# A change to a kernel

A Trainium2 kernel in Tile. Each change is traced through the code before it is run; then its result is given, and at the end why.

## The inputs

The reference program's inputs, by name, type and shape:

~~~text
x: float32 [8, 112, 256]
ctx_1024: float32 [8, 375, 256]
g_xattn: float32 [2]
g_ffn: float32 [2]
L0_xattn_Wq: float32 [256, 256]
L0_xattn_Wkv: float32 [256, 512]
L0_xattn_Wp: float32 [256, 256]
L0_xattn_bp: float32 [256]
L0_xattn_ln_g: float32 [16]
L0_xattn_ln_b: float32 [16]
L0_ffn_weight: float32 [256, 256]
L0_ffn_aux_weight1: float32 [256, 256]
L0_ffn_aux_weight2: float32 [256, 256]
L0_ffn_bias: float32 [256]
L1_xattn_Wq1: float32 [256, 512]
L1_xattn_Wk1: float32 [256, 512]
L1_xattn_Wv1: float32 [256, 512]
L1_xattn_Wk2: float32 [256, 512]
L1_xattn_Wv2: float32 [256, 512]
L1_xattn_Wo: float32 [512, 256]
L1_xattn_bo: float32 [256]
L1_ffn_gate_w: float32 [8, 256]
L1_ffn_gate_up_proj: float32 [8, 2048, 256]
L1_ffn_down_proj: float32 [8, 256, 1024]
~~~

## The kernel

This version passes the check below.

~~~python
import math
from contextlib import ExitStack
import concourse.bass as bass
import concourse.tile as tile
from concourse import mybir
from concourse._compat import with_exitstack
F32 = mybir.dt.float32
F32R = mybir.dt.float32r
BF16 = mybir.dt.bfloat16
F16 = mybir.dt.float16
I32 = mybir.dt.int32
U32 = mybir.dt.uint32
AF = mybir.ActivationFunctionType
ALU = mybir.AluOpType
AX = mybir.AxisListType
PSUM = bass.MemoryType.PSUM
DRAM = bass.MemoryType.DRAM
B, T, S, D = 8, 112, 375, 256
NT = B * T
SC, NSC = 125, 3
TS = T + S
TSE = TS + 1
H0, D0 = 16, 16
H1, D1 = 8, 64
INNER = H1 * D1
E, IM = 8, 1024
CAP = 288
CT = 96
NOV = 5
ROWS = CAP + 128 * NOV
XW = D + 2
EPS = 1e-5
NST, NP, NK = 2, 9, 2
PREP0, SEC0 = -0.9, 1.2
LOG_PS = math.log(2.0 ** 15)
@with_exitstack
def tile_flamingo(ctx: ExitStack, tc: tile.TileContext, x, ctxT, g_x, g_f, wq, wkv, wp, bp, ln_g, ln_b,
                  f0T, f1T, f2, fb, wq1, wk1, wv1, wk2, wv2, wo, bo, gateT, gupT, dnT, cst, ids0, out):
    nc = tc.nc
    cp = ctx.enter_context(tc.tile_pool(name="cp", bufs=1))
    ps = ctx.enter_context(tc.tile_pool(name="ps", bufs=2, space=PSUM))
    dp = ctx.enter_context(tc.tile_pool(name="dp", bufs=1, space=DRAM))
    att = ExitStack()
    wk = ctx.enter_context(tc.tile_pool(name="wk", bufs=2))
    wp_ = att.enter_context(tc.tile_pool(name="wp", bufs=1))
    def mm(name, cols=512, dt=F32):
        return ps.tile([128, cols], dt, tag="mm", name=name, bufs=2)
    def mm3(o, ah, al, bh, bl, first, last):
        nc.tensor.matmul(o, ah, bh, start=first, stop=False)
        nc.tensor.matmul(o, ah, bl, start=False, stop=False)
        nc.tensor.matmul(o, al, bh, start=False, stop=last)
    def split(hi, lo, src, hi_eng=None, lo_eng=None):
        he, le = hi_eng or nc.scalar, lo_eng or nc.vector
        if he is nc.scalar:
            he.copy(hi, src)
        else:
            he.tensor_copy(hi, src)
        le.tensor_sub(lo, src, hi.bitcast(F32))
    NCST = cst.shape[1]
    cs = cp.tile([128, NCST], F32, name="cs")
    nc.sync.dma_start(out=cs, in_=cst)
    ident = cs[:, 0:128]
    iota8 = cs[:T, 240:248]
    erow = cs[:T, 248:256]
    tokid = cs[:T, 256:264]
    tri = cp.tile([T, T], BF16, name="tri")
    nc.gpsimd.tensor_copy(tri, cs[:T, 128:240])
    ones = cp.tile([T, T], BF16, name="ones")
    nc.vector.memset(ones, 1.0)
    half = cp.tile([128, 1], F32, name="half")
    nc.vector.memset(half, -0.5)
    def rows(src, n, name):
        t = cp.tile([128, n], F32, name=name)
        nc.sync.dma_start(out=t, in_=src.rearrange("(o n) -> o n", o=1).broadcast_to([128, n]))
        return t
    xt = {}
    def load_x(b):
        t = wk.tile([T, D], F32, tag="x", name=f"x{b}", bufs=3)
        nc.sync.dma_start(out=t, in_=x[b * T:(b + 1) * T, :])
        c = wk.tile([128, 2, S + 1], F32, tag="c", name=f"c{b}", bufs=1)
        nc.sync.dma_start(out=c, in_=ctxT[b].rearrange("(k p) s -> p k s", p=128))
        xt[b] = (t, c)
    load_x(0)
    gt = cp.tile([128, 4], F32, name="gt")
    nc.sync.dma_start(out=gt[:, 0:2], in_=g_x.rearrange("(o n) -> o n", o=1).broadcast_to([128, 2]))
    nc.sync.dma_start(out=gt[:, 2:4], in_=g_f.rearrange("(o n) -> o n", o=1).broadcast_to([128, 2]))
    nc.scalar.activation(gt, gt, AF.Tanh)
    tgx = [gt[:T, 0:1], gt[:T, 1:2]]
    tgf = [gt[:T, 2:3], gt[:T, 3:4]]
    lnc = cp.tile([128, 2], F32, name="lnc")
    for i, v in enumerate((ln_g, ln_b)):
        for j in range(8):
            nc.sync.dma_start(out=lnc[16 * j:16 * j + 16, i:i + 1], in_=v.rearrange("(n o) -> n o", o=1))
    def load_w(src, n, name, centre=0):
        kc = src.shape[0] // 128
        raw = wk.tile([128, 4 * TS], F32, tag="st", name=name + "r", bufs=NST)
        rv = raw[:, :kc * n].rearrange("p (k n) -> p k n", k=kc)
        nc.sync.dma_start(out=rv, in_=src.rearrange("(k p) n -> p k n", p=128))
        if centre:
            for k in range(kc):
                hv = rv[:, k, :centre].rearrange("p (h d) -> p h d", d=D0)
                sm = wk.tile([128, centre // D0], F32, tag="sm", name=f"{name}s{k}")
                nc.vector.tensor_reduce(sm, hv, AX.X, ALU.add)
                nc.vector.scalar_tensor_tensor(
                    hv, sm.unsqueeze(2).broadcast_to([128, centre // D0, D0]), -1.0 / D0, hv, ALU.mult, ALU.add)
        hi = wp_.tile([128, kc, n], F32R, name=name + "h")
        lo = wp_.tile([128, kc, n], F32R, name=name + "l")
        split(hi, lo, rv)
        return hi, lo
    Wq = load_w(wq, D, "wq", D)
    Wkv = load_w(wkv, 2 * D, "wkv", D)
    bpt = rows(bp, D, "bpt")
    bot = rows(bo, D, "bot")
    fbt = rows(fb, D, "fbt")
    nc.vector.tensor_scalar(bpt, bpt, gt[:, 0:1], None, ALU.mult)
    nc.vector.tensor_scalar(bot, bot, gt[:, 1:2], None, ALU.mult)
    Wp = load_w(wp, D, "wp")
    fw = []
    for i, f in enumerate((f0T, f1T, f2)):
        t = wk.tile([128, 2, D], F32, tag=("kh", "kl", "kqh")[i], name=f"fw{i}", bufs=(NK, NK, 2)[i])
        nc.sync.dma_start(out=t, in_=f.rearrange("(k p) n -> p k n", p=128))
        fw.append(t)
    w12 = wk.tile([128, 2, D], F32, tag="kql", name="w12", bufs=2)
    Wf = (wp_.tile([128, 2, D], F32R, name="wfh"), wp_.tile([128, 2, D], F32R, name="wfl"))
    for st in range(2):
        lt, rt = (fw[1], fw[2]) if st == 0 else (fw[0], w12)
        for m in range(2):
            p = mm(f"wf{st}{m}")
            for k in range(2):
                nc.tensor.matmul(p[:, :D], lt[:, k, m * 128:(m + 1) * 128], rt[:, k, :],
                                 start=k == 0, stop=k == 1)
            if st == 0:
                nc.scalar.copy(w12[:, m, :], p[:, :D])
            else:
                split(Wf[0][:, m, :], Wf[1][:, m, :], p[:, :D])
    Wq1 = load_w(wq1, INNER, "wq1")
    Wk1 = load_w(wk1, INNER, "wk1")
    Wv1 = load_w(wv1, INNER, "wv1")
    Wk2 = load_w(wk2, INNER, "wk2")
    Wv2 = load_w(wv2, INNER, "wv2")
    Wo = load_w(wo, D, "wo")
    gw = cp.tile([128, 2, E], F32, name="gw")
    nc.sync.dma_start(out=gw, in_=gateT.rearrange("(k p) e -> p k e", p=128))
    vvs = []
    for i in range(2):
        v = cp.tile([SC, NSC, H0, 3 * D0 + 1], BF16, name=f"vv{i}")
        nc.gpsimd.memset(v[:, :, :, 3 * D0:], 1.0)
        vvs.append(v)
    v2 = cp.tile([SC, NSC, H1, D1 + 1], F32, name="v2")
    nc.gpsimd.memset(v2[:, :, :, D1:], 1.0)
    v1 = cp.tile([T, H1, D1 + 1], F32, name="v1")
    nc.gpsimd.memset(v1[:, :, D1:], 1.0)
    pts = []
    for i in range(3):
        v = cp.tile([SC, 2, 4, 128], F16, name=f"pt{i}")
        nc.gpsimd.memset(v, 0.0)
        pts.append(v)
    xs = dp.tile([E * ROWS, XW], F32, name="xs")
    zt = wk.tile([128, 4 * TS], F32, tag="st", name="z0", bufs=NST)
    nc.gpsimd.memset(zt, 0.0)
    z0 = zt[:116, :4 * XW].rearrange("p (j c) -> p j c", j=4)
    for i in range(2):
        nc.sync.dma_start(out=z0[:, :, D], in_=ids0[:, i, :])
        for e in range(E):
            r0 = e * ROWS + i * 464
            nc.sync.dma_start(out=xs[r0:r0 + 464, :].rearrange("(p j) c -> p j c", p=116), in_=z0)
    nc.sync.dma_start(out=out[NT:NT + CAP, :].rearrange("(p j) c -> p j c", p=72), in_=z0[:72, :, :D])
    def layernorm(dst, src, nm):
        st = wk.tile([T, 6], F32, tag="bs", name=nm + "s")
        nc.vector.bn_stats(st, src)
        mv = wk.tile([T, 4], F32, tag="mv", name=nm + "m")
        nc.vector.bn_aggr(mv[:, 0:2], st)
        nc.gpsimd.tensor_scalar(mv[:, 2:3], mv[:, 1:2], EPS, None, ALU.add)
        nc.gpsimd.tensor_tensor(mv[:, 3:4], mv[:, 2:3], half[:T], ALU.pow)
        nc.vector.tensor_scalar(dst, src, mv[:, 0:1], mv[:, 3:4], ALU.subtract, ALU.mult)
    def transT(src, nm, n=2, tag=""):
        p = ps.tile([128, n, T], F32, tag="T", name=nm + "p", bufs=2)
        for k in range(n):
            nc.tensor.transpose(p[:, k, :], src[:, k * 128:(k + 1) * 128], ident[:T, :T])
        hi = wk.tile([128, n, T], F32R, tag=f"th{n}{tag}", name=nm + "h", bufs=1 if tag else 4 // n)
        lo = wk.tile([128, n, T], F32R, tag=f"tl{n}{tag}", name=nm + "l", bufs=1 if tag else 4 // n)
        split(hi, lo, p)
        return hi, lo
    def proj(o, at, W, lo=0, n=None):
        n = n or W[0].shape[2]
        kc = W[0].shape[1]
        for k in range(kc):
            mm3(o, at[0][:, k, :], at[1][:, k, :], W[0][:, k, lo:lo + n], W[1][:, k, lo:lo + n],
                k == 0, k == kc - 1)
    NI = IM // 128
    def moe(mo):
        Xs = {}
        def rows_of(e):
            r0 = e * ROWS
            X = wk.tile([CT, 3, XW], F32, tag=("qk", "c")[e % 2], name=f"X{e}", bufs=1)
            nc.sync.dma_start(out=X, in_=xs[r0:r0 + CAP, :].rearrange("(j p) c -> p j c", p=CT))
            idu = wk.tile([CT, 3], U32, tag="idu", name=f"idu{e}")
            nc.vector.tensor_copy(idu, X[:, :, D])
            xh = mo.tile([128, 2, CAP], F32R, tag="xh", name=f"xh{e}", bufs=2)
            xl = mo.tile([128, 2, CAP], F32R, tag="xl", name=f"xl{e}", bufs=2)
            for k in range(2):
                p = ps.tile([128, CAP], F32, tag="T", name=f"Xt{e}{k}", bufs=2)
                for j in range(3):
                    nc.tensor.transpose(p[:, j * CT:(j + 1) * CT], X[:, j, k * 128:(k + 1) * 128], ident[:CT, :CT])
                split(xh[:, k, :], xl[:, k, :], p)
            Xs[e] = (X, idu, xh, xl)
        ws = {}
        def weights(e, i):
            wr = mo.tile([128, 6, 128], F32, tag="wr", name=f"wr{e}{i}", bufs=4)
            for u in range(2):
                c0 = u * IM + i * 128
                nc.sync.dma_start(out=wr[:, 2 * u:2 * u + 2, :],
                                  in_=gupT[e, :, c0:c0 + 128].rearrange("(k p) n -> p k n", p=128))
            nc.sync.dma_start(out=wr[:, 4:6, :].rearrange("p m n -> p (m n)"), in_=dnT[e, i * 128:(i + 1) * 128, :])
            wh = mo.tile([128, 6, 128], F32R, tag="wh", name=f"wh{e}{i}", bufs=5)
            wl = mo.tile([128, 6, 128], F32R, tag="wl", name=f"wl{e}{i}", bufs=5)
            split(wh, wl, wr)
            ws[e, i] = (wh, wl)
        hs = {}
        def up(e, i):
            X, idu, xh, xl = Xs[e]
            wh, wl = ws[e, i]
            gu = []
            for u in range(2):
                p = ps.tile([128, CAP], F32, tag=("S", "mm")[u], name=f"g{e}{i}{u}", bufs=2)
                for k in range(2):
                    mm3(p, wh[:, 2 * u + k, :], wl[:, 2 * u + k, :], xh[:, k, :], xl[:, k, :], k == 0, k == 1)
                gu.append(p)
            sg = mo.tile([128, CAP], F32, tag="sg", name=f"sg{e}{i}", bufs=2)
            nc.scalar.activation(sg, gu[0], AF.Silu)
            h = mo.tile([128, CAP], F32, tag="h", name=f"h{e}{i}", bufs=2)
            nc.vector.tensor_mul(h, gu[1], sg)
            hh = mo.tile([128, CAP], F32R, tag="hh", name=f"hh{e}{i}", bufs=4)
            hl = mo.tile([128, CAP], F32R, tag="hl", name=f"hl{e}{i}", bufs=4)
            split(hh, hl, h)
            hs[e, i] = (hh, hl)
        ys = {}
        def down(e, i):
            if i == 0:
                ys[e] = [ps.tile([128, CAP], F32, tag="av", name=f"y{e}{m}", bufs=2) for m in range(2)]
            wh, wl = ws.pop((e, i))
            hh, hl = hs.pop((e, i))
            for m in range(2):
                mm3(ys[e][m], wh[:, 4 + m, :], wl[:, 4 + m, :], hh, hl, i == 0, i == NI - 1)
            if i == NI - 1:
                yt = mo.tile([128, 2, CAP], F32, tag="ys", name=f"ys{e}", bufs=1)
                nc.scalar.copy(yt[:, 0, :], ys[e][0])
                nc.vector.tensor_copy(yt[:, 1, :], ys[e][1])
                ys[e] = yt
        def back(e):
            X, idu = Xs.pop(e)[:2]
            for j in range(3):
                p = ps.tile([128, 2, 128], F32, tag="T", name=f"yt{e}{j}", bufs=2)
                for m in range(2):
                    nc.tensor.transpose(p[:CT, m, :], ys[e][:, m, j * CT:(j + 1) * CT], ident)
                yo = mo.tile([CT, D], F32, tag="yo", name=f"yo{e}{j}", bufs=3)
                nc.vector.tensor_scalar(yo.rearrange("p (m n) -> p m n", m=2), p[:CT], X[:, j, D + 1:], None, ALU.mult)
                nc.gpsimd.indirect_dma_start(
                    out=out, out_offset=bass.IndirectOffsetOnAxis(ap=idu[:, j:j + 1], axis=0),
                    in_=yo, in_offset=None, compute_op=ALU.add)
        chunks = [(e, i) for e in range(E) for i in range(NI)]
        for c in range(2):
            weights(*chunks[c])
        rows_of(0)
        for c in range(len(chunks) + 3):
            if c + 2 < len(chunks):
                weights(*chunks[c + 2])
            if c < len(chunks):
                e, i = chunks[c]
                if i == 4 and e + 1 < E:
                    rows_of(e + 1)
                up(e, i)
            if 2 <= c < len(chunks) + 2:
                down(*chunks[c - 2])
            if c >= 3 and chunks[c - 3][1] == NI - 1:
                back(chunks[c - 3][0])
    def rsqrt_newton(y, v, t):
        nc.vector.tensor_scalar(y.bitcast(I32), v.bitcast(I32), -0.5, 1597463007.0, ALU.mult, ALU.add)
        for _ in range(3):
            nc.vector.tensor_mul(t, y, y)
            nc.vector.scalar_tensor_tensor(t, t, -0.5, v, ALU.mult, ALU.mult)
            nc.vector.scalar_tensor_tensor(y, t, 1.5, y, ALU.add, ALU.mult)
    xnf, x2f = {}, {}
    ctxs, stacks = {}, {}
    def prep(b):
        xb, cb = xt[b]
        vv = vvs[b % 2]
        ch = wk.tile([128, 2, S + 1], F32R, tag="ch", name=f"ch{b}", bufs=3)
        cl = wk.tile([128, 2, S + 1], F32R, tag="cl", name=f"cl{b}", bufs=3)
        ctxs[b] = (ch, cl)
        split(ch, cl, cb)
        if b + 1 < B:
            load_x(b + 1)
        xn = wk.tile([T, D], F32, tag="xn", name=f"xn{b}")
        layernorm(xn, xb, f"ln0{b}")
        yield
        ssq = wk.tile([128, 4, H0], F32, tag="ssq", name=f"ssq{b}", bufs=1)
        nc.gpsimd.memset(ssq, 1.0)
        qk = wk.tile([128, 4, D], F32, tag="qk", name=f"qk{b}", bufs=1)
        for j in (1, 2, 3, 0):
            n = T if j == 0 else SC
            if j == 0:
                xT = transT(xn, f"xT{b}")
            p = mm(f"kv{b}{j}")
            if j == 0:
                proj(p[:n, :D], xT, Wq)
            else:
                c0 = (j - 1) * SC
                for k in range(2):
                    mm3(p[:n, :], ch[:, k, c0:c0 + n], cl[:, k, c0:c0 + n], Wkv[0][:, k, :], Wkv[1][:, k, :],
                        k == 0, k == 1)
            s2 = wk.tile([128, D], F32, tag="s2", name=f"s2{b}{j}", bufs=1)
            nc.scalar.activation(s2[:n], p[:n, :D], AF.Square, scale=0.25)
            nc.scalar.copy(qk[:n, j, :], p[:n, :D])
            nc.vector.tensor_reduce(ssq[:n, j, :], s2[:n].rearrange("p (h d) -> p h d", d=D0), AX.X, ALU.add)
            if j:
                c = j - 1
                pv = p[:n, D:].rearrange("p (h d) -> p h d", d=D0)
                r1 = wk.tile([128, H0, D0], F32, tag="r1", name=f"r1{b}{j}", bufs=1)
                nc.scalar.copy(vv[:, c, :, 0:D0], pv)
                nc.vector.tensor_sub(r1[:n], pv, vv[:, c, :, 0:D0])
                nc.gpsimd.tensor_copy(vv[:, c, :, D0:2 * D0], r1[:n])
                nc.gpsimd.tensor_sub(vv[:, c, :, 2 * D0:3 * D0], r1[:n], vv[:, c, :, D0:2 * D0])
            yield
        rs = wk.tile([128, 4, H0], F32, tag="rs", name=f"rs{b}", bufs=1)
        rt = wk.tile([128, 4, H0], F32, tag="rt", name=f"rt{b}", bufs=1)
        nc.vector.tensor_scalar(ssq, ssq, EPS, None, ALU.add)
        rsqrt_newton(rs, ssq, rt)
        for j in range(4):
            n = T if j == 0 else SC
            v = qk[:n, j, :].rearrange("p (h d) -> p h d", d=D0)
            nc.vector.tensor_mul(v, v, rs[:n, j, :].unsqueeze(2).broadcast_to([n, H0, D0]))
        yield
        sts = []
        stacks[b] = sts
        for k in range(2):
            p = ps.tile([128, 512], F32, tag="T", name=f"kt{b}{k}", bufs=2)
            for j in range(4):
                n = T if j == 0 else SC
                o = 0 if j == 0 else T + (j - 1) * SC
                nc.tensor.transpose(p[:, o:o + n], qk[:n, j, k * 128:(k + 1) * 128], ident[:n, :n])
            kq = wk.tile([128, TSE], F32, tag="P", name=f"kq{b}{k}", bufs=NP)
            kqh = wk.tile([128, TSE], F32R, tag="kqh", name=f"kqh{b}{k}", bufs=2)
            kql = wk.tile([128, TSE], F32R, tag="kql", name=f"kql{b}{k}", bufs=2)
            nc.vector.tensor_scalar(kq[:, :TS], p[:, :TS], lnc[:, 0:1], lnc[:, 1:2], ALU.mult, ALU.add)
            nc.scalar.copy(kqh[:, :TS], kq[:, :TS])
            nc.gpsimd.tensor_sub(kql[:, :TS], kq[:, :TS], kqh.bitcast(F32)[:, :TS])
            dh = dp.tile([128, TS], F32R, tag="dh", name=f"dh{b}{k}", bufs=3)
            dl = dp.tile([128, TS], F32R, tag="dl", name=f"dl{b}{k}", bufs=3)
            st = wk.tile([128, 4, TS], F32R, tag="st", name=f"st{b}{k}", bufs=NST)
            sts.append(st)
            dhf, dlf, stf = dh.bitcast(F32), dl.bitcast(F32), st.bitcast(F32)
            nc.sync.dma_start(out=dhf, in_=kqh.bitcast(F32)[:, :TS])
            nc.sync.dma_start(out=dlf, in_=kql.bitcast(F32)[:, :TS])
            dhv = dhf.rearrange("(p e r) s -> e r p s", e=2, r=D0)
            dlv = dlf.rearrange("(p e r) s -> e r p s", e=2, r=D0)
            for e in range(2):
                o = 64 * e
                nc.sync.dma_start(out=stf[o:o + 16], in_=dhv[e])
                nc.sync.dma_start(out=stf[o + 16:o + 32, :, :T], in_=dhv[e][:, :, :T])
                nc.sync.dma_start(out=stf[o + 16:o + 32, :, T:], in_=dlv[e][:, :, T:])
                nc.sync.dma_start(out=stf[o + 32:o + 48, :, :T], in_=dlv[e][:, :, :T])
                nc.sync.dma_start(out=stf[o + 32:o + 48, :, T:], in_=dhv[e][:, :, T:])
            yield
    npt = [0]
    def zipped(*gens):
        gens = list(gens)
        while gens:
            for q in list(gens):
                try:
                    next(q)
                    yield
                except StopIteration:
                    gens.remove(q)
    def first(b):
        vv, sts, xb = vvs[b % 2], stacks.pop(b), xt.pop(b)[0]
        at = wk.tile([T, D], F32, tag="at", name=f"at{b}", bufs=1)
        Ps, pls, avs = {}, {}, {}
        def scores(g):
            for i in range(4):
                h = 4 * g + i
                o, pr, st = 64 * (h % 2), h // 2 % 4, sts[h // 8]
                s = ps.tile([128, 512], F32, tag="S", name=f"S{b}{h}", bufs=2)
                nc.tensor.matmul(s[:T, :S + 1], st[o:o + 48, pr, :T], st[o:o + 48, pr, T - 1:], start=True, stop=True)
                mx = wk.tile([T, 1], F32, tag="mx", name=f"mx{b}{h}", bufs=4)
                nc.vector.tensor_reduce(mx, s[:T, 1:S + 1], AX.X, ALU.max)
                nb = wk.tile([T, 1], F32, tag="nb", name=f"nb{b}{h}", bufs=4)
                nc.vector.tensor_scalar(nb, mx, -4.0, LOG_PS, ALU.mult, ALU.add)
                P = wk.tile([128, TSE], F32, tag="P", name=f"P{b}{h}", bufs=NP)
                Ps[h] = P
                nc.scalar.activation(P[:T, :S], s[:T, 1:S + 1], AF.Exp, bias=nb, scale=4.0)
                if i % 2:
                    yield
        def values(g):
            if g % 2 == 0:
                avs[0] = ps.tile([128, 8, 3 * D0 + 1], F32, tag="av", name=f"av{b}{g}", bufs=2)
            av = avs[0]
            for c in range(NSC):
                pt = pts[npt[0] % len(pts)]
                npt[0] += 1
                p = ps.tile([128, 4, T], F32, tag="T", name=f"pt{b}{g}{c}", bufs=2)
                for i in range(4):
                    nc.tensor.transpose(p[:SC, i, :], Ps[4 * g + i][:T, c * SC:(c + 1) * SC], ident[:T, :T])
                nc.scalar.copy(pt[:, 0, :, :T], p[:SC])
                nc.vector.tensor_sub(pt[:, 1, :, :T], p[:SC], pt[:, 0, :, :T])
                pls[g, c] = pt
                yield
                if c:
                    weigh(av, g, c - 1)
            yield
            weigh(av, g, NSC - 1)
            if g % 2 == 1:
                a3 = wk.tile([T, 8, D0], F32, tag="a3", name=f"a3{b}{g}", bufs=1)
                rc = wk.tile([T, 8], F32, tag="rc", name=f"rc{b}{g}")
                nc.vector.reciprocal(rc, av[:T, :, 3 * D0])
                nc.vector.tensor_reduce(a3, av[:T, :, :3 * D0].rearrange("p h (u d) -> p h d u", u=3), AX.X, ALU.add)
                o = (g // 2) * 128
                nc.vector.tensor_mul(at[:, o:o + 128].rearrange("p (h d) -> p h d", d=D0), a3,
                                     rc.unsqueeze(2).broadcast_to([T, 8, D0]))
        def weigh(av, g, c):
            for i in range(4):
                h = 4 * g + i
                for u in range(2):
                    nc.tensor.matmul(av[:, h % 8, :], pls[g, c][:, u, i, :], vv[:, c, h, :],
                                     start=h % 8 == 0 and c == 0 and u == 0,
                                     stop=h % 8 == 7 and c == NSC - 1 and u == 1)
        yield from scores(0)
        for g in range(4):
            vs = values(g)
            if g < 3:
                yield from zipped(vs, scores(g + 1))
            else:
                yield from vs
        aT = transT(at, f"aT{b}")
        p = mm(f"op{b}")
        proj(p[:T, :D], aT, Wp)
        xr = wk.tile([T, D], F32, tag="xr", name=f"xr{b}", bufs=1)
        nc.gpsimd.tensor_add(xr, xb, bpt[:T])
        x1 = wk.tile([T, D], F32, tag="x1", name=f"x1{b}", bufs=1)
        nc.vector.scalar_tensor_tensor(x1, p[:T, :D], tgx[0], xr, ALU.mult, ALU.add)
        xn1 = wk.tile([T, D], F32, tag="xn", name=f"xn1{b}")
        layernorm(xn1, x1, f"ln1{b}")
        yield
        xT1 = transT(xn1, f"xT1{b}")
        p = mm(f"ff{b}")
        proj(p[:T, :D], xT1, Wf)
        f = wk.tile([T, D], F32, tag="f", name=f"f{b}", bufs=1)
        nc.vector.tensor_add(f, p[:T, :D], fbt[:T])
        nc.scalar.activation(f, f, AF.Tanh)
        x2 = wk.tile([T, D], F32, tag="x2", name=f"x2{b}")
        nc.vector.scalar_tensor_tensor(x2, f, tgf[0], x1, ALU.mult, ALU.add)
        xn2 = wk.tile([T, D], F32, tag="xn", name=f"xn2{b}")
        layernorm(xn2, x2, f"ln2{b}")
        x2f[b] = (x2, transT(xn2, f"xT2{b}", tag="x"))
        yield
    macc = [None]
    def second(b):
        x2, xT2 = x2f.pop(b)
        ch, cl = ctxs.pop(b)
        qh = wk.tile([128, 4, T], F32R, tag="th4", name=f"qh{b}", bufs=1)
        ql = wk.tile([128, 4, T], F32R, tag="tl4", name=f"ql{b}", bufs=1)
        for i, W in enumerate((Wq1, Wk1)):
            p = mm(f"q1{b}{i}")
            proj(p[:T, :], xT2, W)
            qn = wk.tile([T, INNER], F32, tag="qn", name=f"qn{b}{i}")
            nc.scalar.activation(qn, p[:T, :], AF.Copy, scale=0.125 if i == 0 else 1.0)
            if i == 0:
                pt_ = ps.tile([128, 4, T], F32, tag="T", name=f"q1t{b}", bufs=2)
                for m in range(4):
                    nc.tensor.transpose(pt_[:, m, :], qn[:, m * 128:(m + 1) * 128], ident[:T, :T])
                split(qh, ql, pt_)
            yield
        p = mm(f"v1{b}")
        proj(p[:T, :], xT2, Wv1)
        nc.scalar.copy(v1[:, :, :D1], p[:T, :].rearrange("p (h d) -> p h d", d=D1))
        yield
        for c in range(NSC):
            p = mm(f"v2{b}{c}")
            c0 = c * SC
            for k in range(2):
                mm3(p[:SC, :], ch[:, k, c0:c0 + SC], cl[:, k, c0:c0 + SC], Wv2[0][:, k, :], Wv2[1][:, k, :],
                    k == 0, k == 1)
            nc.scalar.copy(v2[:, c, :, :D1], p[:SC, :].rearrange("p (h d) -> p h d", d=D1))
            yield
        khl = {}
        def keys(m):
            kh = wk.tile([128, TSE], F32R, tag="kh", name=f"kh{b}{m}", bufs=NK)
            kl = wk.tile([128, TSE], F32R, tag="kl", name=f"kl{b}{m}", bufs=NK)
            pt_ = ps.tile([128, T], F32, tag="T", name=f"k1t{b}{m}", bufs=2)
            nc.tensor.transpose(pt_, qn[:, m * 128:(m + 1) * 128], ident[:T, :T])
            split(kh[:, :T], kl[:, :T], pt_)
            p = mm(f"k2{b}{m}")
            w = slice(m * 128, (m + 1) * 128)
            for k in range(2):
                mm3(p[:, :S + 1], Wk2[0][:, k, w], Wk2[1][:, k, w], ch[:, k, :], cl[:, k, :], k == 0, k == 1)
            split(kh[:, T:], kl[:, T:], p[:, :S + 1])
            khl[m] = kh, kl
        o1 = wk.tile([T, INNER], F32, tag="o1", name=f"o1{b}", bufs=1)
        Ps = {}
        def scores(h):
            r, m = slice(64 * (h % 2), 64 * (h % 2) + 64), h // 2
            kh, kl = khl[m]
            s = ps.tile([128, 512], F32, tag="S", name=f"S1{b}{h}", bufs=2)
            mm3(s[:T, :TSE], qh[r, m, :], ql[r, m, :], kh[r, :], kl[r, :], True, True)
            nb = wk.tile([T, 1], F32, tag="nb", name=f"nb1{b}{h}", bufs=4)
            nc.vector.tensor_reduce(nb, s[:T, :TS], AX.X, ALU.max, negate=True)
            P = wk.tile([128, TSE], F32, tag="P", name=f"P1{b}{h}", bufs=NP)
            Ps[h] = P
            nc.scalar.activation(P[:T, :TS], s[:T, :TS], AF.Exp, bias=nb)
        def values(g):
            av = ps.tile([128, 4, D1 + 1], F32, tag="av", name=f"av1{b}{g}", bufs=2)
            pl = []
            for c in range(5):
                if c < 4:
                    c0, n = (0, T) if c == 0 else (T + (c - 1) * SC, SC)
                    p = ps.tile([128, 4, T], F32, tag="T", name=f"p1t{b}{g}{c}", bufs=2)
                    for i in range(4):
                        nc.tensor.transpose(p[:n, i, :], Ps[4 * g + i][:T, c0:c0 + n], ident[:T, :T])
                    pt = wk.tile([128, 4, T], F32, tag="pt1", name=f"p1s{b}{g}{c}", bufs=3)
                    if c % 2:
                        nc.scalar.copy(pt[:n], p[:n])
                    else:
                        nc.vector.tensor_copy(pt[:n], p[:n])
                    pl.append((pt, n))
                    yield
                if c:
                    pt, n = pl[c - 1]
                    for i in range(4):
                        h = 4 * g + i
                        nc.tensor.matmul(av[:T, i, :], pt[:n, i, :], v1[:, h, :] if c == 1 else v2[:, c - 2, h, :],
                                         start=i == 0 and c == 1, stop=i == 3 and c == 4)
                    yield
            rc = wk.tile([T, 4], F32, tag="rc1", name=f"rc1{b}{g}")
            nc.vector.reciprocal(rc, av[:T, :, D1])
            nc.vector.tensor_mul(o1[:, g * 256:(g + 1) * 256].rearrange("p (h d) -> p h d", d=D1), av[:T, :, :D1],
                                 rc.unsqueeze(2).broadcast_to([T, 4, D1]))
        def scored(ms):
            for m in ms:
                if m < 3:
                    keys(m + 1)
                    yield
                for h in (2 * m, 2 * m + 1):
                    scores(h)
                    yield
        keys(0)
        yield
        yield from scored((0, 1))
        yield from zipped(values(0), scored((2, 3)))
        yield from values(1)
        oT = transT(o1, f"oT{b}", 4)
        p = mm(f"oo{b}")
        proj(p[:T, :D], oT, Wo)
        xr = wk.tile([T, D], F32, tag="xr", name=f"xr2{b}", bufs=1)
        nc.gpsimd.tensor_add(xr, x2, bot[:T])
        x3 = wk.tile([T, D], F32, tag="f", name=f"x3{b}", bufs=1)
        nc.vector.scalar_tensor_tensor(x3, p[:T, :D], tgx[1], xr, ALU.mult, ALU.add)
        nc.sync.dma_start(out=out[b * T:(b + 1) * T, :], in_=x3)
        yield
        R = wk.tile([T, 2, XW], F32, tag="o1", name=f"R{b}", bufs=1)
        layernorm(R[:, 0, :D], x3, f"ln3{b}")
        nc.gpsimd.tensor_copy(R[:, 1, :D], R[:, 0, :D])
        p = ps.tile([128, 2, T], F32, tag="T", name=f"gT{b}", bufs=2)
        for k in range(2):
            nc.tensor.transpose(p[:, k, :], R[:, 0, k * 128:(k + 1) * 128], ident[:T, :T])
        gT = wk.tile([128, 2, T], F32, tag="P", name=f"gTs{b}", bufs=NP)
        nc.scalar.copy(gT, p)
        pg = mm(f"lg{b}")
        for k in range(2):
            nc.tensor.matmul(pg[:T, :E], gT[:, k, :], gw[:, k, :], start=k == 0, stop=k == 1)
        sm = wk.tile([T, 64], F32, tag="gs", name=f"gs{b}")
        lg, m8, ex, den, w1, slot, idf = (sm[:, 0:8], sm[:, 8:16], sm[:, 16:17], sm[:, 17:18], sm[:, 18:19],
                                          sm[:, 20:22], sm[:, 22:24])
        oh = sm[:, 24:40].rearrange("p (k e) -> p k e", k=2)
        base = sm[:, 40:48]
        prod = sm[:, 48:64].rearrange("p (k e) -> p k e", k=2)
        iu = wk.tile([T, 10], U32, tag="iu", name=f"iu{b}")
        nc.vector.tensor_copy(lg, pg[:T, :E])
        nc.vector.max(m8, lg)
        nc.vector.max_index(iu[:, 0:8], m8, lg)
        nc.vector.tensor_copy(idf, iu[:, 0:2])
        nc.vector.tensor_tensor(oh, iota8.unsqueeze(1).broadcast_to([T, 2, E]),
                                idf.unsqueeze(2).broadcast_to([T, 2, E]), ALU.is_equal)
        M = wk.tile([T, E], BF16, tag="M", name=f"M{b}")
        nc.vector.tensor_add(M, oh[:, 0, :], oh[:, 1, :])
        pp = mm(f"pf{b}")
        nc.tensor.matmul(pp[:T, :E], tri, M, start=True, stop=b == 0)
        if b:
            nc.tensor.matmul(pp[:T, :E], ones, macc[0], start=False, stop=True)
        ma = wk.tile([T, E], BF16, tag="ma", name=f"ma{b}")
        if b:
            nc.vector.tensor_add(ma, macc[0], M)
        else:
            nc.vector.tensor_copy(ma, M)
        macc[0] = ma
        nc.scalar.activation(ex, m8[:, 0:1], AF.Exp, bias=m8[:, 1:2], scale=-1.0)
        nc.vector.tensor_scalar(den, ex, 1.0, None, ALU.add)
        nc.vector.reciprocal(w1, den)
        nc.vector.tensor_scalar(R[:, 0, D + 1:], w1, tgf[1], None, ALU.mult)
        nc.vector.tensor_mul(R[:, 1, D + 1:], R[:, 0, D + 1:], ex)
        nc.gpsimd.tensor_copy(R[:, :, D], tokid[:, b:b + 1].broadcast_to([T, 2]))
        nc.vector.tensor_add(base, pp[:T, :E], erow)
        nc.vector.tensor_mul(prod, oh, base.unsqueeze(1).broadcast_to([T, 2, E]))
        nc.vector.tensor_reduce(slot, prod, AX.X, ALU.add)
        nc.vector.tensor_copy(iu[:, 8:10], slot)
        for k in range(2):
            nc.gpsimd.indirect_dma_start(
                out=xs, out_offset=bass.IndirectOffsetOnAxis(ap=iu[:, 8 + k:9 + k], axis=0),
                in_=R[:, k, :], in_offset=None)
        yield
    def chain(fn, units, start, span):
        for b in range(B):
            for j, _ in enumerate(fn(b)):
                yield start + b + span * min((j + 1) / units, 1.0)
    streams = [chain(prep, 8, PREP0, 0.7), chain(first, 41, 0.0, 1.0), chain(second, 40, SEC0, 1.0)]
    pos = [PREP0, 0.0, SEC0]
    while streams:
        i = pos.index(min(pos))
        try:
            pos[i] = next(streams[i])
        except StopIteration:
            del streams[i], pos[i]
    att.close()
    moe(ctx.enter_context(tc.tile_pool(name="mo", bufs=2)))
_INS = ["x", "ctxT", "g_x", "g_f", "wq", "wkv", "wp", "bp", "ln_g", "ln_b", "f0T", "f1T", "f2", "fb",
        "wq1", "wk1", "wv1", "wk2", "wv2", "wo", "bo", "gateT", "gupT", "dnT", "cst", "ids0"]
def arrange(inp):
    import numpy as np
    def tr(a):
        return np.ascontiguousarray(np.swapaxes(np.asarray(a), -1, -2))
    f32 = np.float32
    cst = np.zeros((128, 264), f32)
    cst[:, 0:128] = np.eye(128, dtype=f32)
    cst[:T, 128:240] = np.triu(np.ones((T, T), f32), 1)
    cst[:, 240:248] = np.arange(E, dtype=f32)
    cst[:, 248:256] = np.arange(E, dtype=f32) * ROWS
    cst[:T, 256:264] = np.arange(T, dtype=f32)[:, None] + T * np.arange(B, dtype=f32)
    ids0 = (NT + np.arange(ROWS) % CAP).astype(f32).reshape(2, 116, 4).transpose(1, 0, 2)
    a = np.asarray
    return {
        "x": a(inp["x"]).reshape(NT, D), "ctxT": np.pad(tr(inp["ctx_1024"]), ((0, 0), (0, 0), (0, 1))),
        "g_x": a(inp["g_xattn"]), "g_f": a(inp["g_ffn"]),
        "wq": a(inp["L0_xattn_Wq"]), "wkv": a(inp["L0_xattn_Wkv"]), "wp": a(inp["L0_xattn_Wp"]),
        "bp": a(inp["L0_xattn_bp"]), "ln_g": a(inp["L0_xattn_ln_g"]), "ln_b": a(inp["L0_xattn_ln_b"]),
        "f0T": tr(inp["L0_ffn_weight"]), "f1T": tr(inp["L0_ffn_aux_weight1"]), "f2": a(inp["L0_ffn_aux_weight2"]),
        "fb": a(inp["L0_ffn_bias"]),
        "wq1": a(inp["L1_xattn_Wq1"]), "wk1": a(inp["L1_xattn_Wk1"]), "wv1": a(inp["L1_xattn_Wv1"]),
        "wk2": a(inp["L1_xattn_Wk2"]), "wv2": a(inp["L1_xattn_Wv2"]),
        "wo": a(inp["L1_xattn_Wo"]), "bo": a(inp["L1_xattn_bo"]),
        "gateT": tr(inp["L1_ffn_gate_w"]), "gupT": tr(inp["L1_ffn_gate_up_proj"]), "dnT": tr(inp["L1_ffn_down_proj"]),
        "cst": cst, "ids0": ids0,
    }
def kernel(**inputs):
    import numpy as np
    import concourse.bacc as bacc
    from concourse.bass_utils import run_bass_kernel_spmd
    nc = bacc.Bacc("TRN2", target_bir_lowering=False, num_devices=1)
    vals = arrange(inputs)
    arrays, args = {}, []
    for name in _INS:
        v = np.ascontiguousarray(vals[name])
        arrays[f"in_{name}"] = v
        args.append(nc.dram_tensor(f"in_{name}", v.shape, mybir.dt.from_np(v.dtype), kind="ExternalInput").ap())
    o = nc.dram_tensor("out_y", (NT + CAP, D), F32, kind="ExternalOutput").ap()
    with tile.TileContext(nc) as tc:
        tile_flamingo(tc, *args, o)
    r = run_bass_kernel_spmd(nc, [arrays], core_ids=[0])
    return r.results[0]["out_y"][:NT].reshape(B, T, D)
~~~

## The check

Each version is built for the chip and then run in the instruction-level simulator with its race detector on. The run must end, and the outputs must be finite and agree with the reference within bounds. A version can fail by a data race, a semaphore race, a deadlock, NaN or inf, wrong values, a read of memory that it has not written, or a refusal by the build. The simulator fills memory that was never written with NaN and refuses most reads of bytes that still belong to an earlier tile. Tile gives a tile its slot at its first write; tiles of one tag take their slots in the order in which the code first writes them, while other ready work may be reordered; a deadlock over slots is found when the kernel is built.

## Change 1, to the kernel above

~~~diff
--- before.py
+++ after.py
@@ -31,7 +31,7 @@
 XW = D + 2
 EPS = 1e-5
 NST, NP, NK = 2, 9, 2
-PREP0, SEC0 = -0.9, 1.2
+PREP0, PREPS, FEED0, FEEDS, SEC0, SECS, GATE0, GATES = -0.9, 0.7, 1.0, 0.4, 1.4, 1.0, 2.4, 0.4
 LOG_PS = math.log(2.0 ** 15)
 @with_exitstack
 def tile_flamingo(ctx: ExitStack, tc: tile.TileContext, x, ctxT, g_x, g_f, wq, wkv, wp, bp, ln_g, ln_b,
@@ -75,7 +75,7 @@
         return t
     xt = {}
     def load_x(b):
-        t = wk.tile([T, D], F32, tag="x", name=f"x{b}", bufs=3)
+        t = wk.tile([T, D], F32, tag="x", name=f"x{b}", bufs=4)
         nc.sync.dma_start(out=t, in_=x[b * T:(b + 1) * T, :])
         c = wk.tile([128, 2, S + 1], F32, tag="c", name=f"c{b}", bufs=1)
         nc.sync.dma_start(out=c, in_=ctxT[b].rearrange("(k p) s -> p k s", p=128))
@@ -281,7 +281,7 @@
             nc.vector.scalar_tensor_tensor(t, t, -0.5, v, ALU.mult, ALU.mult)
             nc.vector.scalar_tensor_tensor(y, t, 1.5, y, ALU.add, ALU.mult)
     xnf, x2f = {}, {}
-    ctxs, stacks = {}, {}
+    ctxs, stacks, ats, o1s = {}, {}, {}, {}
     def prep(b):
         xb, cb = xt[b]
         vv = vvs[b % 2]
@@ -431,7 +431,11 @@
                 yield from zipped(vs, scores(g + 1))
             else:
                 yield from vs
+        ats[b] = (at, xb)
+    def feed(b):
+        at, xb = ats.pop(b)
         aT = transT(at, f"aT{b}")
+        yield
         p = mm(f"op{b}")
         proj(p[:T, :D], aT, Wp)
         xr = wk.tile([T, D], F32, tag="xr", name=f"xr{b}", bufs=1)
@@ -439,18 +443,23 @@
         x1 = wk.tile([T, D], F32, tag="x1", name=f"x1{b}", bufs=1)
         nc.vector.scalar_tensor_tensor(x1, p[:T, :D], tgx[0], xr, ALU.mult, ALU.add)
         xn1 = wk.tile([T, D], F32, tag="xn", name=f"xn1{b}")
+        yield
         layernorm(xn1, x1, f"ln1{b}")
         yield
         xT1 = transT(xn1, f"xT1{b}")
+        yield
         p = mm(f"ff{b}")
         proj(p[:T, :D], xT1, Wf)
+        yield
         f = wk.tile([T, D], F32, tag="f", name=f"f{b}", bufs=1)
         nc.vector.tensor_add(f, p[:T, :D], fbt[:T])
         nc.scalar.activation(f, f, AF.Tanh)
         x2 = wk.tile([T, D], F32, tag="x2", name=f"x2{b}")
         nc.vector.scalar_tensor_tensor(x2, f, tgf[0], x1, ALU.mult, ALU.add)
         xn2 = wk.tile([T, D], F32, tag="xn", name=f"xn2{b}")
+        yield
         layernorm(xn2, x2, f"ln2{b}")
+        yield
         x2f[b] = (x2, transT(xn2, f"xT2{b}", tag="x"))
         yield
     macc = [None]
@@ -547,7 +556,11 @@
         yield from scored((0, 1))
         yield from zipped(values(0), scored((2, 3)))
         yield from values(1)
+        o1s[b] = (o1, x2)
+    def gate(b):
+        o1, x2 = o1s.pop(b)
         oT = transT(o1, f"oT{b}", 4)
+        yield
         p = mm(f"oo{b}")
         proj(p[:T, :D], oT, Wo)
         xr = wk.tile([T, D], F32, tag="xr", name=f"xr2{b}", bufs=1)
@@ -559,11 +572,13 @@
         R = wk.tile([T, 2, XW], F32, tag="o1", name=f"R{b}", bufs=1)
         layernorm(R[:, 0, :D], x3, f"ln3{b}")
         nc.gpsimd.tensor_copy(R[:, 1, :D], R[:, 0, :D])
+        yield
         p = ps.tile([128, 2, T], F32, tag="T", name=f"gT{b}", bufs=2)
         for k in range(2):
             nc.tensor.transpose(p[:, k, :], R[:, 0, k * 128:(k + 1) * 128], ident[:T, :T])
         gT = wk.tile([128, 2, T], F32, tag="P", name=f"gTs{b}", bufs=NP)
         nc.scalar.copy(gT, p)
+        yield
         pg = mm(f"lg{b}")
         for k in range(2):
             nc.tensor.matmul(pg[:T, :E], gT[:, k, :], gw[:, k, :], start=k == 0, stop=k == 1)
@@ -582,6 +597,7 @@
                                 idf.unsqueeze(2).broadcast_to([T, 2, E]), ALU.is_equal)
         M = wk.tile([T, E], BF16, tag="M", name=f"M{b}")
         nc.vector.tensor_add(M, oh[:, 0, :], oh[:, 1, :])
+        yield
         pp = mm(f"pf{b}")
         nc.tensor.matmul(pp[:T, :E], tri, M, start=True, stop=b == 0)
         if b:
@@ -609,10 +625,13 @@
         yield
     def chain(fn, units, start, span):
         for b in range(B):
+            yield start + b
             for j, _ in enumerate(fn(b)):
                 yield start + b + span * min((j + 1) / units, 1.0)
-    streams = [chain(prep, 8, PREP0, 0.7), chain(first, 41, 0.0, 1.0), chain(second, 40, SEC0, 1.0)]
-    pos = [PREP0, 0.0, SEC0]
+    plan = [(prep, 8, PREP0, PREPS), (first, 34, 0.0, 1.0), (feed, 7, FEED0, FEEDS), (second, 34, SEC0, SECS),
+            (gate, 6, GATE0, GATES)]
+    streams = [chain(*q) for q in plan]
+    pos = [q[2] for q in plan]
     while streams:
         i = pos.index(min(pos))
         try:
~~~

### Trace

1. The hunks, in order.
 - Constants: SEC0 goes from 1.2 to 1.4. PREPS, FEED0, FEEDS, SECS, GATE0 = 2.4 and GATES = 0.4 are new.
 - `load_x`: tag "x" goes from 3 to 4 buffers.
 - Dicts `ats` and `o1s` are added.
 - `first` ends at `ats[b] = (at, xb)`.
 - `second` ends at `o1s[b] = (o1, x2)`. Its tail becomes `gate`, with more yields (tags o1, T, th4, tl4, mm, xr, f, P, and the routing tiles).
 - `chain` yields `start + b` before each trip. Five streams are listed, and unit counts change.

2. Tag "x". `[T, D]` F32 is 1 KiB a partition, so growth is 1 KiB. x(b) is loaded in prep(b-1) at b-1.9. x(b-4) is last read by feed(b-4) near b-2.94, which is earlier. This closes.

3. Does each dict entry exist before its pop? `pos.index(min(pos))` takes the lowest index on a tie.
 - first(b) runs 2 + 6·3 + 4 = 24 yields of 34 units, so it ends at b+0.706. feed(b) begins at b+1.0, so `ats` is set.
 - feed(b) has 8 yields against 7 units. Yield 7 sits at (1.0+b)+0.4, before `x2f[b] =` has run, and second(b) starts at 1.4+b. In doubles both sums round to the same value for b = 0..7 (1.4, 2.4, 3.4, ...), and feed has index 2 against 3, so `x2f` is set first.
 - second(b) has 7 + 6 + 13 + 8 = 34 yields. Yield 34 sits at (1.4+b)+1.0, and gate(b) starts at 2.4+b. These also round equal, and second has index 3 against 4, so `o1s[b]` is set before the pop.
 All three pops are served.

4. Tag "at" (one buffer). feed(b-1) reads `at` at position b, straight after first(b) chunk 0. at(b) is first written when g = 1 ends, chunk 14, b+0.41. The read comes earlier, so this closes.

5. Tag "ch" (three buffers). ch(b) is written at b-0.9. ch(b-3) is last read in `keys(3)`, chunk 14 of second(b-3), at b-3+1.4+0.412 = b-1.19. The order holds.

6. Tag "st" (two buffers). prep(b) writes st k=1 at b-0.2875. `scores(3)` of first(b-1) ends at chunk 17, b-0.5. This closes.

7. Tag "P" (nine buffers), period frame with first(b+1) starting at 0. At 0, second holds heads 0..6, seven tiles. Heads 0 and 1 of first fill nine. Head 2 must wait for second's transposes `p1t` c=3 at 0.0765. In between lies first's `pt` c=0 at 0.0588, on tag T. Does it block? Its first write is the transpose of head 0, which is available, so it takes one of the two T slots and the other serves c=3. That frees four P tiles. This place does not lock by itself.

8. Tag "o1" (one buffer). Code order is o1(b) at b+2.165, oT(b) reading it at b+2.4, R(b) at b+2.53 and the scatters at b+2.73, then o1(b+1) at b+3.165. Nothing overlaps.

9. Tags "th4" and "tl4". Two writers share them. In `second`, `qh = wk.tile([128, 4, T], F32R, tag="th4", ..., bufs=1)` is filled by `split(qh, ql, pt_)`. In `gate`, `oT = transT(o1, f"oT{b}", 4)` gives tag `f"th{n}{tag}"` = "th4" with `bufs=4 // n` = 1. Formerly one generator wrote both, so the order was qh(0), oT(0), qh(1). What is the order now?

10. Hand run at 2.4. second(0) sits at yield 34, 1.4+0+1.0 = 2.4. Gate's position is 2.4. feed(1) reaches 2.4 and, with index 2, finishes first, setting `x2f[1]`. Stream 3 then runs `o1s[0] = ...`, its loop goes to b = 1, and it yields 1.4+1 = 2.4. Position 2.4 is still the minimum, and index 3 is below 4. So stream 3 is called again and runs chunk 0 of second(1): q1 projection, transposes, `split(qh, ql, pt_)`. It moves to 2.4+1/34 = 2.429. Only then does gate run, yielding 2.4 once and then emitting transT oT0. Code order is qh(0), qh(1), oT(0). The same ties hold for later b.

11. So oT(0)'s `hi`, on th4, must wait until qh(1) is released. Readers of qh(1): `mm3(s[:T, :TSE], qh[r, m, :], ql[r, m, :], kh[r, :], ...)`, for heads 0..7 of second(1). Can those run while oT(0) waits?

12. They need `kh`, `kl` from `keys(m)`, and each keys call takes `p = mm(f"k2{b}{m}")`, tag "mm" (two buffers). Positions: gate chunk 1 emits `p = mm(f"oo{b}")` and `proj(p[:T, :D], oT, Wo)` at 2.4+0.4/6 = 2.467. In second(1), q1 is at 2.4, k1 at 2.429 and v1 at 2.459, all ahead of oo. But v2 c=0 is at 2.488 and keys(0) is chunk 6, at 2.4+6/34 = 2.576. So on tag "mm" oo(0) precedes k2(1, 0) in code order, and tiles of one tag are first written in that order.

13. The first write of oo(0) is a matmul whose stationary operand is `oT[0][:, 0, :]`, the blocked th4 tile. The circle: oT hi(0) needs qh(1) released; that needs the scores of second(1); they need keys(0), hence mm tile k2; k2 comes after oo(0) in tag order; oo(0) needs oT hi(0). Could reordering break it? Other ready work may move, but neither the th4 nor the mm order may, and each has its own edge in the circle. A free mm slot does not help, because order decides. The circle stands.

14. Remaining places. vvs parity: first(b-2) ends at b-1.294, before prep(b) at b-0.9. Tag "av": first's g=0 pair and second's two tiles never need a third slot by code order. The moved operands keep their engines and memories: `xr` still adds on GpSimd from SBUF only, and PSUM is still read by vector and scalar, which the Trainium skill's PSUM page permits.

15. Weighing. The circle through th4 and mm arises at 2.4 on every schedule, as the order comes from Python ties that the numbers fix, and slots are resolved when the kernel is built. Nothing executes before that, so no race or value fault can be met earlier. The forecast is a deadlock over slots found at build.

Verdict before the run: it deadlocks (chance of passing: 4 in 100).

### Result

The version deadlocked.

~~~text
DeadlockException: Deadlock detected!
Tile x6_3483 (needed by I-3484, InstDMACopy from kernel.py::79) is waiting for a slot of tag 'x' of pool 'wk' (bufs=4); all of that tag's slots are held by x2_456, x3_950, x4_1706, x5_2594.
Tile xr2_2554 (needed by I-2555, InstTensorTensor from kernel.py::442) is waiting for a slot of tag 'xr' of pool 'wk' (bufs=1); all of that tag's slots are held by xr20_2104.
Tile ch4_2590 (needed by I-2592, InstTensorCopy from kernel.py::55) is waiting for a slot of tag 'ch' of pool 'wk' (bufs=3); all of that tag's slots are held by ch1_452, ch2_946, ch3_1702.
Tile oT0h_2015 (needed by I-2017, InstTensorCopy from kernel.py::55) is waiting for a slot of tag 'th4' of pool 'wk' (bufs=1); all of that tag's slots are held by qh1_1992.
Tile c5_2596 (needed by I-2597, InstDMACopy from kernel.py::81) is waiting for a slot of tag 'c' of pool 'wk' (bufs=1); all of that tag's slots are held by c4_1708.
Tile ssq5_3566 (needed by I-3567, InstMemset from kernel.py::298) is waiting for a slot of tag 'ssq' of pool 'wk' (bufs=1); all of that tag's slots are held by ssq4_2677.
If the tiles on a line above must be live at the same time, raise bufs= for their tag or give some of them another tag.
  line 683, in kernel: with tile.TileContext(nc) as tc:
~~~

## Trying a fix

Steps 9 to 13 found this fault. The message's `oT0h_2015` waits for the single "th4" slot held by `qh1_1992`, as step 10's code order predicts; the waits on x, xr, ch, c and ssq queue up behind it. `oT` needs slots that `qh` does not hold.

~~~diff
--- before.py
+++ after.py
@@ -178,6 +178,8 @@
         for k in range(n):
             nc.tensor.transpose(p[:, k, :], src[:, k * 128:(k + 1) * 128], ident[:T, :T])
-        hi = wk.tile([128, n, T], F32R, tag=f"th{n}{tag}", name=nm + "h", bufs=1 if tag else 4 // n)
-        lo = wk.tile([128, n, T], F32R, tag=f"tl{n}{tag}", name=nm + "l", bufs=1 if tag else 4 // n)
+        hi = wk.tile([128, n, T], F32R, tag="kh" if n == 4 else f"th{n}{tag}", name=nm + "h",
+                     bufs=NK if n == 4 else 1 if tag else 2)
+        lo = wk.tile([128, n, T], F32R, tag="kl" if n == 4 else f"tl{n}{tag}", name=nm + "l",
+                     bufs=NK if n == 4 else 1 if tag else 2)
         split(hi, lo, p)
         return hi, lo
~~~

`oT` moves to "kh" and "kl". Its 1792 bytes fit their 2048-byte slots, so no space is added. It lives from 2.4 to 2.467, after the scores of second(0) at 2.047 and before `keys(0)` of second(1) at 2.576, so two slots suffice. The remaining risk is tag "P", where code order asks for more than nine tiles near each start of `first` from first(2) on; by recount, transposes on the second "T" slot release them. Chance of passing: 82 in 100.

The patched version passed the check.

The build now ends and the check passes, which bears out the wait on "th4" as the fault; no other deadlock, on "P" either, stood behind it. The edges through "mm" were not tested alone, and the patched version was not run on a chip. The patch cures the fault for the check and keeps all five streams. It gives up some freedom: `oT` and the keys tiles now take turns in "kh" and "kl". A second "th4" and "tl4" buffer is another place to mend, but it needs more space.

## Why change 1 failed

Tile gives the slots of one tag in the order in which the code first writes them, so a one-buffer tile must be released before the next writer can start, even if that release depends on work behind the waiting one. In the original kernel one generator wrote both users of "th4", so `oT` was written and read before the next `qh` was reached.

On a chip. The build stops while the instructions are being ordered, so no program exists and nothing reaches a chip.

The trace in hindsight. Steps 9 and 10 found the shared one-buffer tag and the order that decides; steps 12 and 13 closed the circle through "mm". The message settles the "th4" order. It does not print the "mm" edge, so steps 12 and 13 stand as the likely reason why `qh1` is not released. Step 7, that tag "P" does not lock by itself, was not run alone, but it agrees with the patched version, which leaves "P" and the positions as they were and passes. The waits on x, xr, ch, c and ssq are consequences that the trace did not list; step 2, on the order over "x", is not contradicted by them.

To carry over. When one generator is split into two interleaved streams, list each tag that either half shares with another stream, work out the new first-write order including position ties, and check, for the number of buffers that the tag has, whether a tile now waits for an earlier tile whose release depends, directly or through the order of another tag, on the waiting tile or its consumer.
